# A change to a kernel

A Trainium2 kernel in raw Bass. Each change is traced through the code before it is run; then its result is given, and at the end why.

## The inputs

From the reference program:

~~~python
kernel_name = 'mk_cond_seq_d2_seqx_r8_b96f96'
~~~

The reference program's inputs, by name, type and shape:

~~~text
x: float32 [2, 512, 144]
cond_1152: float32 [2, 144]
L0_cond_ln1_w: float32 [144]
L0_cond_ln1_b: float32 [144]
L0_cond_wq: float32 [144, 144]
L0_cond_wk: float32 [144, 144]
L0_cond_wv: float32 [144, 144]
L0_cond_wo: float32 [144, 144]
L0_cond_wo_b: float32 [144]
L0_cond_ln2_w: float32 [144]
L0_cond_ln2_b: float32 [144]
L0_cond_fc1_w: float32 [144, 576]
L0_cond_fc1_b: float32 [576]
L0_cond_fc2_w: float32 [576, 144]
L0_cond_fc2_b: float32 [144]
L0_cond_ada_w: float32 [144, 864]
L0_cond_ada_b: float32 [864]
L1_cond_w_adaln: float32 [144, 864]
L1_cond_b_adaln: float32 [864]
L1_cond_w_qkv: float32 [144, 432]
L1_cond_b_qkv: float32 [432]
L1_cond_w_proj: float32 [144, 144]
L1_cond_b_proj: float32 [144]
L1_cond_w_gate: float32 [144, 4]
L1_cond_w1: float32 [4, 144, 576]
L1_cond_b1: float32 [4, 576]
L1_cond_w2: float32 [4, 576, 144]
L1_cond_b2: float32 [4, 144]
~~~

## The kernel

This version passes the check below. Parts that the changes do not touch are left out, as marked.

~~~python
import concourse.bass as bass
from concourse import mybir
from contextlib import ExitStack
fp32 = mybir.dt.float32
bf16 = mybir.dt.bfloat16
ALU = mybir.AluOpType
ACT = mybir.ActivationFunctionType
AX = mybir.AxisListType
P = 128
B, S, D = 2, 512, 144
T = S // P
C = B * T
NH, HD = 16, 9
G4 = 4
NHG = NH // G4
NPAIR = B * NH // 2
DT = D - P
NPART = 6
TR_ = NPART * DT
TB_ = TR_ + 3
HID = 4 * D
E = 4
NM0 = -(-HID // P)
NM1 = E * HID // P
# ... lines 25 to 30 left out
Q_PART = ((0, 1, 2), (3, 4), (5,))
K_PART = ((0, 3, 5), (1, 4), (2,))
def two_blocks(nc, x, cond_t, consts, ada, rows, wqkv, w_tails, wo, w1, we_tails, w2, out):
    ctx = ExitStack()
    with ctx:
# ... lines 36 to 39 left out
        A_PROB, A_KT, A_QT, A_QK = 0, 16384, 16384 + 8192, 16384 + 8192 + 4096
# ... lines 41 to 48 left out
        qk = b16(A_QK, 8192).rearrange("p (k b t h c) -> p k b t h c", k=2, b=B, t=T, h=NH)
# ... lines 50 to 52 left out
        hT = f32(o, C * P).rearrange("p (b s) -> p b s", b=B)
        o += C * P
        hR = b16(o, C * P // 2).rearrange("p (b s) -> p b s", b=B)
# ... lines 56 to 76 left out
        NW = 2 * 3 * D + HID + E
# ... lines 78 to 83 left out
        NE = E * HID
        e_src = f32(A_QT, NE)
        e_a = b16(A_QT + NE, HID // 2)
        e_b = f32(A_QT + NE + HID // 2, HID)
        e_c = b16(A_QT + NE + HID // 2 + HID, HID // 2)
        hm0 = f32(A_PROB, B * NM0 * S).rearrange("p (b m s) -> p b m s", b=B, m=NM0)
# ... lines 90 to 94 left out
        X = sb("X", [P, C, D])
        qkv = sb("qkv", [P, C, 3 * D])
        o_tok = sb("o_tok", [P, C, D])
        wq_m = sb("wq_m", [P, 2, 3 * D])
        w_tail = sb("w_tail", [P, NW], bf16)
        we_tail = sb("we_tail", [P, NE], bf16)
        w1d = sb("w1d", [P, HID])
        wog_m = sb("wog_m", [P, B, 2, D])
        wog_t = sb("wog_t", [DT, B, 2, D])
        w2g = sb("w2g", [P, B, NM0, D])
        gbias = sb("gbias", [P, B, 3, D])
        graw = we_tail[:, :].bitcast(fp32)[:, 0:3 * B * D].rearrange("p (s b d) -> p s b d", s=3, b=B)
        g_last = sb("g_last", [P, B, D])
        NC_ = (P, 4, 4, 4, NM0 + NM1, E)
        cst = sb("cst", [P, sum(NC_)])
        idf, cm, ct, pick, b1c, gate_m = [cst[:, sum(NC_[:n]):sum(NC_[:n + 1])] for n in range(6)]
        vS = sb("vS", [P, 2, T, G4, 32])
        oS = sb("oS", [P, S])
        idb = sb("idb", [P, P], bf16)
# ... lines 114 to 117 left out
        ab_m = sb("ab_m", [P, 2, 2, 2, B])
# ... lines 119 to 125 left out
        rc = sb("rc", [P, T, G4])
# ... lines 127 to 129 left out
        lw = sb("lw", [P, C, E])
# ... lines 131 to 134 left out
        oT = hT
        oTt = t_h
        ps = ctx.enter_context(nc.psum_tensor("ps", [P, 8, 512], fp32))
        psb = [ps[:, n, :].bitcast(bf16) for n in range(8)]
        TRB, PVB = 7, 6
        NAMES = """x_in0 x_in1 cond_in consts_in ada1_in adat_in adag_in adar_in gb_in wo_in w2d_in wq_in wt_in
        wt2_in w1d_in et_in one_v ones_h wt_p
        we_in out_done id_b silu_a silu_v mod_mm mod_v cb_v gate_mm gates_v gated kt_zero qk_pad vs_pad
        wt_v et_v half_set ln_stats ln_aggr ln_ve ln_y ln_z ln_zt ln_ht ln_r
        qkv_mm qkv_ev xb o_tr oT_ev oTt_ev proj_mm x_new fc1_mm gelu fc2_mm lg_mm route ln_tail gates_a bias2 moe_mm
        moe_acc fin""".split()
        s = {n: sem(n) for n in NAMES}
        AT = """st ex sm mx nstep tq tk evq evk pv oev ot on vs spv spa spp qz""".split()
        a = [{n: sem(f"{n}{l}") for n in AT} for l in range(2)]
        block = ctx.enter_context(nc.Block())
        def pos(i, k):
            q, r = divmod(k, 4)
# ... lines 152 to 164 stand in the diff
        @block.sync
        def _(sp):
            sp.dma_start(X[:, 0:T, :], x[0:S, :].rearrange("(c p) d -> p c d", p=P)).then_inc(s["x_in0"], 16)
            sp.dma_start(ada_m[:, 0:NN], ada[0:P, 0:NN]).then_inc(s["ada1_in"], 16)
            sp.dma_start(ada_t[0:DT + 1, :], ada[P:D + 1, :]).then_inc(s["adat_in"], 16)
            sp.dma_start(cst[:, :], consts).then_inc(s["consts_in"], 16)
            sp.dma_start(X[:, T:C, :], x[S:B * S, :].rearrange("(c p) d -> p c d", p=P)).then_inc(s["x_in1"], 16)
            sp.dma_start(w_src[0:TB_, 0:3 * D], w_tails[:, 0:3 * D]).then_inc(s["wt_in"], 16)
            sp.dma_start(ada_m[:, NN:NN + NG], ada[0:P, NN:NN + NG]).then_inc(s["adag_in"], 16)
            sp.dma_start(wq_m[:, :, :], wqkv.rearrange("l p f -> p l f")).then_inc(s["wq_in"], 16)
# ... lines 175 to 202 left out
        def _(pool):
# ... lines 204 to 227 left out
                        pool.tensor_tensor(wog_m[:, b, l, :], wog_m[:, 1, l, :], graw[:, 2 * l, b, :], ALU.mult).then_inc(s["gated"], 1)
                        pool.tensor_tensor(wog_t[:, b, l, :], wog_t[:, 1, l, :], graw[0:DT, 2 * l, b, :], ALU.mult).then_inc(s["gated"], 1)
                for b in range(B):
                    for n, sec in enumerate((0, 2, 1)):
                        pool.tensor_tensor(gbias[:, b, n, :], gbias[:, 1, n, :], graw[:, sec, b, :], ALU.mult).then_inc(s["gated"], 1)
# ... lines 233 to 238 left out
                        pool.tensor_tensor(w2g[0:r, b, m, :], w2g[0:r, 1, m, :], graw[0:r, 1, b, :], ALU.mult).then_inc(s["gated"], 1)
# ... lines 240 to 295 left out
        def _(act):
# ... lines 297 to 301 left out
            def modulate(n, b):
                if n == 0:
                    act.wait_ge(s["mod_v"], 6)
                elif n == 1:
                    act.wait_ge(s["mod_v"], MODV)
                act.wait_ge(s["ln_zt"], 4 * n + 2 * b + 1)
                act.activation(hT[:, b, :], ps[:, b, :], ACT.Identity,
                               scale=ab_m[:, n // 2, n % 2, 0, b:b + 1],
                               bias=ab_m[:, n // 2, n % 2, 1, b:b + 1]).then_inc(s["ln_ht"], 1)
                act.wait_ge(s["ln_zt"], 4 * n + 2 * b + 2)
                for d in (t_a, t_h):
                    act.activation(d[0:TR_, b, :], ps[0:TR_, 2 + b, :], ACT.Identity,
                                   scale=ab_t[:, n // 2, n % 2, 0, b:b + 1],
                                   bias=ab_t[:, n // 2, n % 2, 1, b:b + 1]).then_inc(s["ln_tail"], 1)
            act.wait_ge(s["wt_in"], 16)
            act.activation(w_a[0:TR_, 0:3 * D], w_src[0:TR_, 0:3 * D], ACT.Copy).then_inc(s["wt_p"], 1)
            for l in range(2):
                q = a[l]
                modulate(2 * l, 0)
                if l == 0:
                    act.wait_ge(s["wt_p"], 2)
                    act.activation(w_c[0:TR_, 0:3 * D], w_b[0:TR_, 0:3 * D], ACT.Copy).then_inc(s["wt_p"], 1)
                modulate(2 * l, 1)
                def copies(b, kq, where):
                    v4 = qkv[:, b * T:(b + 1) * T, kq * D:kq * D + G4 * HD].rearrange("p t (h d) -> p t h d", h=G4)
                    act.wait_ge(s["qkv_ev"], 8 * l + 4 * b + 4)
                    for g in where[0][1:]:
                        act.activation(qk[:, kq, b, :, 0:G4, g * HD:(g + 1) * HD], v4, ACT.Copy).then_inc(q["spa"], 1)
                    act.wait_ge(q["spv"], 8 * b + 4 * kq + 2)
# ... lines 331 to 345 stand in the diff
                        if has(i, k, peeled):
                            if j == 0 and not (peeled and 4 * i + k < 4):
                                act.wait_ge(q["pv"], 8 * i + 2 * (k - pp) - 4)
                            act.wait_ge(q["st"], 16 * i + 4 * k + j + 1)
                            act.activation(prob[:, b, 2 * pp:2 * pp + 2, j, :], ps[:, 2 * (j % 2):2 * (j % 2) + 2, :],
                                           ACT.Exp, scale=1.0 / 3.0).then_inc(q["ex"], 1)
                        if j == 0 and k % 2 == 0 and (not peeled or 4 <= 4 * i + k <= NPAIR + 2):
                            g = 2 * i + (k - 4) // 2
                            act.wait_ge(q["pv"], 4 * g + 4)
                            act.activation(oS[:, :], ps[:, PVB, :], ACT.Copy).then_inc(q["oev"], 1)
                        if j == 0 and has(i, k + 3, peeled):
                            hg3, b3, p3 = pos(i, k + 3)
                            act.wait_ge(q["tk"], 4 * i + k + 4)
# ... lines 359 to 361 left out
                            for hh in range(2):
                                act.activation(kT[64 * hh:64 * hh + 64, b3, bass.ds(4 * hg3 + 2 * p3 + hh, 1), :],
                                               psb[TRB][64 * hh:64 * hh + 64, 0:S].rearrange("p (a s) -> p a s", a=1),
                                               ACT.Copy).then_inc(q["evk"], 1)
# ... lines 366 to 395 stand in the diff
        @block.vector
        def _(v):
            def parts_of_weights(src, ta, tb, tc, dst, name, at, rows=TR_):
                v.tensor_copy(ta, src).then_inc(s[name], 1)
                v.wait_ge(s[name], at + 1)
                v.scalar_tensor_tensor(tb, ta, pick[0:rows, 2:3], src, ALU.mult, ALU.add).then_inc(s[name], 1)
                v.wait_ge(s[name], at + 2)
                v.tensor_copy(tc, tb).then_inc(s[name], 1)
                v.wait_ge(s[name], at + 3)
                v.scalar_tensor_tensor(dst, tc, pick[0:rows, 3:4], tb, ALU.mult, ALU.add).then_inc(s[name], 1)
# ... lines 406 to 416 left out
            def stats(n, b):
                for t in range(T):
                    if n == 0:
                        v.wait_ge(s[f"x_in{b}"], 16)
                    else:
                        v.wait_ge(s["x_new"], 8 * (n - 1) + b * T + t + 1)
                    v.bn_stats(st6[:, b, t, :], X[:, b * T + t, :]).then_inc(s["ln_stats"], 1)
                for t in range(T):
                    v.wait_ge(s["ln_stats"], 8 * n + 4 * b + t + 1)
                    v.bn_aggr(mv[:, b, t, :], st6[:, b, t, :]).then_inc(s["ln_aggr"], 1)
                v.wait_ge(s["ln_aggr"], 8 * n + 4 * b + 4)
                v.tensor_scalar(ln4[:, 0, b, :], mv[:, b, :, 1], EPS[n // 2], None, ALU.add).then_inc(s["ln_ve"], 1)
            def normalise(n, b):
                v.wait_ge(s["ln_y"], 2 * n + b + 1)
                for t in range(T):
                    v.tensor_scalar(z[:, b, t, 0:P], X[:, b * T + t, 0:P], mv[:, b, t, 0:1], ln4[:, 1, b, t:t + 1],
                                    ALU.subtract, ALU.mult).then_inc(s["ln_z"], 1)
                for t in range(T):
                    v.tensor_scalar(z[:, b, t, P:P + TR_].rearrange("p (g d) -> p g d", g=NPART),
                                    X[:, b * T + t, P:D].rearrange("p (g d) -> p g d", g=1).to_broadcast([P, NPART, DT]),
                                    mv[:, b, t, 0:1], ln4[:, 1, b, t:t + 1],
                                    ALU.subtract, ALU.mult).then_inc(s["ln_z"], 1)
            def tails(n, b):
                at = 6 * n + 3 * b
                v.wait_ge(s["ln_tail"], 4 * n + 2 * b + 2)
                v.scalar_tensor_tensor(t_b[0:TR_, b, :], t_a[0:TR_, b, :], pick[0:TR_, 0:1], t_h[0:TR_, b, :],
                                       ALU.mult, ALU.add).then_inc(s["ln_r"], 1)
                v.wait_ge(s["ln_r"], at + 1)
                v.tensor_copy(t_c[0:TR_, b, :], t_b[0:TR_, b, :]).then_inc(s["ln_r"], 1)
                v.wait_ge(s["ln_r"], at + 2)
                v.scalar_tensor_tensor(hR[0:TR_, b, :], t_c[0:TR_, b, :], pick[0:TR_, 1:2], t_b[0:TR_, b, :],
                                       ALU.mult, ALU.add).then_inc(s["ln_r"], 1)
# ... lines 449 to 452 left out
                    v.tensor_scalar(sc[:, n, :], ps[0:r, bank, o + (2 * n + 1) * B:o + (2 * n + 2) * B], 1.0, None, ALU.add).then_inc(s["mod_v"], 1)
                v.wait_ge(s["mod_v"], at + 2)
                for sc, ab, col, o, r in halves_:
                    v.tensor_scalar(ab[:, 0, n, 0, :], sc[:, n, :], col[0:r, 2 * n:2 * n + 1], None, ALU.mult).then_inc(s["mod_v"], 1)
                    v.scalar_tensor_tensor(ab[:, 0, n, 1, :], sc[:, n, :], col[0:r, 2 * n + 1:2 * n + 2],
                                           ps[0:r, bank, o + 2 * n * B:o + (2 * n + 1) * B], ALU.mult, ALU.add).then_inc(s["mod_v"], 1)
            def modulation1():
                for ab, o, r in ((ab_m, 0, P), (ab_t, 16, TR_)):
                    cols = ps[0:r, 3, o + 4 * B:o + 8 * B].rearrange("p (n m b) -> p n m b", n=2, m=2)
                    v.tensor_scalar(ab[:, 1, :, 0, :], cols[:, :, 1, :], 1.0, None, ALU.add).then_inc(s["mod_v"], 1)
                    v.tensor_copy(ab[:, 1, :, 1, :], cols[:, :, 0, :]).then_inc(s["mod_v"], 1)
            def split_tails(at, lo, hi):
                cs, n = slice(lo, hi), hi - lo
                parts_of_weights(w_src[0:TB_, cs], w_a[0:TB_, 0:n], w_b[0:TB_, 0:n], w_c[0:TB_, 0:n], w_tail[0:TB_, cs], "wt_v", at, TB_)
# ... lines 467 to 479 left out
            normalise(0, 1)
            v.wait_ge(s["wt_p"], 3)
            v.scalar_tensor_tensor(w_tail[0:TR_, 0:3 * D], w_c[0:TR_, 0:3 * D], pick[0:TR_, 3:4],
                                   w_b[0:TR_, 0:3 * D], ALU.mult, ALU.add).then_inc(s["wt_p"], 1)
            for l in range(2):
                q = a[l]
                if l == 0:
                    tails(0, 0)
                    tails(0, 1)
# ... lines 489 to 505 stand in the diff
                        v4 = qkv[:, b * T:(b + 1) * T, kq * D:kq * D + G4 * HD].rearrange("p t (h d) -> p t h d", h=G4)
                        r4 = spl[:, kq].rearrange("p t (h d) -> p t h d", h=G4)
                        def put(g):
                            return qk[:, kq, b, :, 0:G4, g * HD:(g + 1) * HD]
                        v.tensor_copy(put(where[0][0]), v4).then_inc(q["spv"], 1)
                        v.wait_ge(q["spv"], at + 1)
                        if b == 1:
                            v.wait_ge(q["spa"], 3 * (kq + 1))
# ... lines 514 to 518 left out
                def half(i, k, peeled):
                    n4 = 4 * i + k
                    hg1, b1, p1 = pos(i, k + 1)
                    qm = qk[:, 0, b1, :, bass.ds(4 * hg1 + 2 * p1, 2), :]
                    m1 = mx[:, (k + 1) % 2]
                    do_q = has(i, k + 1, peeled)
                    at = 16 * i + 4 * (k + 1)
# ... lines 526 to 543 stand in the diff
                                            rc[:, :, :].rearrange("p t (h o) -> p t h o", o=1).to_broadcast([P, T, G4, HD]),
                                            ALU.mult).then_inc(q["on"], 1)
                        if do_q and n == 0:
# ... lines 547 to 555 left out
                            v.wait_ge(q["nstep"], at + 3)
                            v.tensor_tensor(qm[:, :, :, MXC + 2], nmx[:, :, :], qm[:, :, :, MXC + 1], ALU.subtract).then_inc(q["nstep"], 1)
                        if do_q and n == 5:
# ... lines 559 to 593 stand in the diff
                v.memset(below[:, e, 0:e], 1.0).then_inc(s["bias2"], 1)
            v.wait_ge(s["lg_mm"], 1)
            v.tensor_copy(lg[:, :, :], ps[:, 0, 0:C * E].rearrange("p (c e) -> p c e", c=C)).then_inc(s["route"], 1)
            v.wait_ge(s["route"], 1)
            v.reduce_max(sm[:, 0, :], lg[:, :, :], AX.X).then_inc(s["moe_acc"], 1)
            v.wait_ge(s["moe_acc"], 1)
            v.tensor_tensor(lw[:, :, :], lg[:, :, :], sm[:, 0, :].rearrange("p (c o) -> p c o", o=1).to_broadcast([P, C, E]),
                            ALU.subtract).then_inc(s["route"], 1)
# ... lines 602 to 646 left out
        def _(pe):
            mm = nc.tensor.matmul
            def columns(l, n):
                bank = (4, 7, 3, 3)[2 * l + n]
                o = 0 if (l, n) == (0, 0) else NG + (2 * l + n) * NN
                for m in range(2):
                    at = (4 * l + 2 * n + m) * B
                    cs = slice(o + m * D, o + m * D + P)
                    mm(ps[:, bank, at:at + B], ada_m[:, cs], c_m[:, 4, :], start=True, stop=False)
                    mm(ps[:, bank, at:at + B], ada_t[0:DT + 1, cs], c_t[:, 4, :], start=False, stop=True)
                for m in range(2):
                    at = 16 + (4 * l + 2 * n + m) * B
                    cs = slice(o + 2 * D + m * TR_, o + 2 * D + (m + 1) * TR_)
                    mm(ps[0:TR_, bank, at:at + B], ada_m[:, cs], c_m[:, 4, :], start=True, stop=False)
                    last = mm(ps[0:TR_, bank, at:at + B], ada_t[0:DT + 1, cs], c_t[:, 4, :], start=False, stop=True)
                return last
# ... lines 663 to 665 left out
            columns(0, 0).then_inc(s["mod_mm"], 1)
            def gate_rows(lo, hi):
                pe.wait_ge(s["cb_v"], 2)
                pe.wait_ge(s["adag_in"], 16)
# ... lines 670 to 676 stand in the diff
            def transpose_z(n, b):
                pe.wait_ge(s["ln_z"], 16 * n + 8 * b + 4)
                if n == 0:
                    pe.wait_ge(s["consts_in"], 16)
                for t in range(T):
                    last = pe.transpose(ps[:, b, t * P:(t + 1) * P], z[:, b, t, 0:P], idf[:, :])
                last.then_inc(s["ln_zt"], 1)
                pe.wait_ge(s["ln_z"], 16 * n + 8 * b + 8)
                for t in range(T):
                    last = pe.transpose(ps[0:TR_, 2 + b, t * P:(t + 1) * P], z[:, b, t, P:P + TR_], idf[:, :])
                last.then_inc(s["ln_zt"], 1)
            def normed(n, b):
                pe.wait_ge(s["ln_ht"], 2 * n + b + 1)
# ... lines 690 to 719 stand in the diff
                        return
                    if not (peeled and n3 == 0):
                        pe.wait_ge(q["evk"], 12 * i + 3 * (k + 3))
                    if not (peeled and n3 < 3):
                        pe.wait_ge(q["evq"], 4 * i + k + 1)
                    if k % 2 == 1 and (not peeled or n3 >= 8):
                        pe.wait_ge(q["on"], 4 * i + 2 * ((k - 3) // 2))
                    if peeled and n3 < 4:
                        b3 = n3 // 2
                        pe.wait_ge(q["spv"], 8 * b3 + 8)
                        pe.wait_ge(q["spa"], 6 * b3 + 6)
                        if l == 1:
# ... lines 732 to 738 stand in the diff
                def ready_max(i, k, peeled):
                    if not has(i, k + 1, peeled):
                        return
                    pe.wait_ge(q["nstep"], 16 * i + 4 * (k + 1) + 4)
                    if peeled and k % 2 == 1 and k + 3 >= NPAIR:
                        pe.wait_ge(q["on"], 2 * ((k - 3) // 2))
                    pe.wait_ge(q["evk"], min(12 * i + 3 * (k + 4), 3 * NPAIR) if peeled else 12 * i + 3 * (k + 4))
                def half(i, k, peeled):
                    n4 = 4 * i + k
# ... lines 748 to 750 left out
                    hg3, b3, p3 = pos(i, k + 3)
                    odd = k % 2 == 1
# ... lines 753 to 758 left out
                    def head_outputs(m, g, u):
# ... lines 760 to 766 left out
                        if m % 2 == 0:
                            pe.wait_ge(q["ex"], 8 * g + 5 + c)
                        for h in range(G4):
                            last = mm(ps[32 * h:32 * h + 32, PVB, h0:h0 + S // 2], vS[:, u, c, h, :],
                                      prob[:, u, h, c, h0:h0 + S // 2], start=(m == 0), stop=(c == T - 1),
                                      tile_position=(0, 32 * h), skip_group_check=True)
                        if m % 2:
                            last.then_inc(q["pv"], 1)
                    for j in range(T):
                        if has(i, k + 2, peeled):
# ... lines 777 to 782 stand in the diff
                                if l == 0 and peeled and k == 0:
                                    pe.wait_ge(s["gates_a"], 3)
                                    pe.wait_ge(s["mod_v"], MODV)
# ... lines 786 to 798 stand in the diff
                        sl = 4 * odd + j
                        if sl and (not peeled or 2 + odd <= n4 <= NPAIR + 1):
                            g = 2 * i + (k - 2 - odd) // 2
# ... lines 802 to 819 stand in the diff
                            for t in range(T):
# ... lines 821 to 900 stand in the diff
                            for e in range(E):
                                if c >= 1:
                                    pe.wait_ge(s["moe_acc"], ROUTE + (c - 1) * E + e + 1)
                                else:
                                    pe.wait_ge(s["route"], 1)
                                lo, hi = e * HID, (e + 1) * HID
                                while lo < hi:
                                    m, r0 = divmod(lo, P)
                                    r1 = min(P, r0 + hi - lo)
                                    pe.wait_ge(s["gelu"], B * NM0 + b * NM1 + m + 1)
                                    last = mm(ps[:, e, 0:D],
                                              hm1[b][r0:r1, m, t * P:(t + 1) * P], w2e[r0:r1, m, :],
# ... lines 913 to 923 stand in the diff
def _lay_out(i):
    import numpy as np
    f = {k: np.asarray(v) for k, v in i.items()}
# ... lines 927 to 934 left out
        for lo in (0, 3):
# ... lines 936 to 986 left out
~~~

## The check

Each version is built for the chip and then run in the instruction-level simulator with its race detector on. The run must end, and the outputs must be finite and agree with the reference within bounds. A version can fail by a data race, a semaphore race, a deadlock, NaN or inf, wrong values, a read of memory that it has not written, or a refusal by the build. The simulator fills memory that was never written with NaN and refuses most reads of bytes that still belong to an earlier tile. The race detector takes semaphore waits and drains, with what follows from them, as order. Queue order serves between TensorE's matmuls and transposes, except in the row-tile case below; on another engine it does not order a compute instruction's write after an earlier compute instruction's read, whatever the distance. It also counts as data races, when nothing orders them, two engines on one PSUM bank and 32-partition quadrant, reads included; two matmuls from different row tiles of one tiling mode into one bank and quadrant; and two Pool instructions in which different Q7 cores both read or both write the same 16 partitions, the cores being counted from each operand's start partition. A wait on an engine's compute instruction covers its earlier compute instructions. Most reads of SBUF or PSUM bytes last written under another tensor's name are refused, padding included.

## Change 1, to the kernel above

~~~diff
--- before.py
+++ after.py
@@ -152,13 +152,15 @@
             hg = i + q
             return min(max(hg, 0), NHG - 1) if isinstance(i, int) else hg, r // 2, r % 2
         LOOP0, LOOPN = 4, 8
-        def halves(eng, half):
-            for h in range(-3, LOOP0):
+        def halves(eng, half, start, before_last=None):
+            for h in range(start, LOOP0):
                 half(0, h, True)
             with eng.Fori(0, LOOPN // 4) as i:
                 for k in range(LOOP0, LOOP0 + 4):
                     half(i, k, False)
-            for h in range(LOOP0 + LOOPN, NPAIR + 4):
+            for h in range(LOOP0 + LOOPN, NPAIR + 3):
+                if before_last and h == NPAIR + 2:
+                    before_last()
                 half(0, h, True)
         def has(i, k, peeled, lo=0):
             return not peeled or lo <= 4 * i + k < NPAIR
@@ -331,15 +333,10 @@
                     g = where[1][1]
                     act.activation(qk[:, kq, b, :, 0:G4, g * HD:(g + 1) * HD],
                                    spl[:, kq].rearrange("p t (h d) -> p t h d", h=G4), ACT.Copy).then_inc(q["spa"], 1)
-                for c in range(C):
-                    act.wait_ge(s["qkv_mm"], 8 * l + c + 1)
-                    act.activation(qkv[:, c, :], ps[:, 4 + c % 4, 0:3 * D], ACT.Copy).then_inc(s["qkv_ev"], 1)
-                    if c == 5:
-                        copies(0, 0, Q_PART)
-                    if c == 6:
-                        copies(0, 1, K_PART)
-                copies(1, 0, Q_PART)
-                copies(1, 1, K_PART)
+                def projected(lo, hi):
+                    for c in range(lo, hi):
+                        act.wait_ge(s["qkv_mm"], 8 * l + c + 1)
+                        act.activation(qkv[:, c, :], ps[:, QKV_BANK[c], 0:3 * D], ACT.Copy).then_inc(s["qkv_ev"], 1)
                 def half(i, k, peeled):
                     hg, b, pp = pos(i, k)
                     for j in range(T):
@@ -366,30 +363,43 @@
                             act.activation(qT[:, b3, bass.ds(2 * hg3 + p3, 1), :],
                                            psb[TRB][:, S:2 * S].rearrange("p (a s) -> p a s", a=1),
                                            ACT.Copy).then_inc(q["evk"], 1)
-                    if l == 0 and peeled and k == -1:
-                        for n in range(3):
-                            w = min(3, 8 - 3 * n) * D
-                            act.wait_ge(s["gate_mm"], min(3 * n + 3, 8))
-                            to = (we_tail[:, :].bitcast(fp32)[:, n * w:(n + 1) * w] if n < 2 else
-                                  g_last[:, :, :].rearrange("p b d -> p (b d)"))
-                            act.activation(to, ps[:, n, 0:w], ACT.Copy).then_inc(s["gates_a"], 1)
-                halves(act, half)
+                projected(0, T)
+                copies(0, 0, Q_PART)
+                copies(0, 1, K_PART)
+                half(0, -3, True)
+                projected(T, T + 2)
+                half(0, -2, True)
+                projected(T + 2, C)
+                copies(1, 0, Q_PART)
+                copies(1, 1, K_PART)
+                half(0, -1, True)
+                if l == 0:
+                    for n in range(3):
+                        w = min(3, 8 - 3 * n) * D
+                        act.wait_ge(s["gate_mm"], min(3 * n + 3, 8))
+                        to = (we_tail[:, :].bitcast(fp32)[:, n * w:(n + 1) * w] if n < 2 else
+                              g_last[:, :, :].rearrange("p b d -> p (b d)"))
+                        act.activation(to, ps[:, GATE_BANK[n], 0:w], ACT.Copy).then_inc(s["gates_a"], 1)
+                halves(act, half, 0)
                 for b in range(B):
                     act.wait_ge(s["o_tr"], 4 * l + 2 * b + 1)
                     act.activation(oT[:, b, :], ps[:, b, :], ACT.Copy).then_inc(s["oT_ev"], 1)
                 modulate(2 * l + 1, 0)
-                modulate(2 * l + 1, 1)
-                if l == 0:
+                if l == 0:
+                    modulate(1, 1)
                     for n in range(B * NM0):
                         b, m = divmod(n, NM0)
                         r = P if m < NM0 - 1 else HID - P * (NM0 - 1)
                         act.wait_ge(s["fc1_mm"], n + 1)
                         act.activation(hm0[0:r, b, m, :], ps[0:r, 4 + n % 4, :], ACT.Gelu, bias=b1c[0:r, m:m + 1]).then_inc(s["gelu"], 1)
                 else:
-                    act.wait_ge(s["route"], 2)
-                    act.activation(lw[:, :, :], lw[:, :, :], ACT.Exp).then_inc(s["route"], 1)
                     for n in range(B * NM1):
                         b, m = divmod(n, NM1)
+                        if n == UP0:
+                            modulate(3, 1)
+                        if n == NM1:
+                            act.wait_ge(s["route"], 2)
+                            act.activation(lw[:, :, :], lw[:, :, :], ACT.Exp).then_inc(s["route"], 1)
                         act.wait_ge(s["fc1_mm"], B * NM0 + n + 1)
                         act.activation(hm1[b][:, m, :], ps[:, 4 + n % 4, :], ACT.Gelu_apprx_tanh,
                                        bias=b1c[:, NM0 + m:NM0 + m + 1]).then_inc(s["gelu"], 1)
@@ -489,17 +499,15 @@
                     v.wait_ge(s["mod_mm"], 2)
                     modulation0(1, 6)
                     v.tensor_copy(idb[:, :], idf[:, :]).then_inc(s["id_b"], 1)
+                    v.wait_ge(s["wt_p"], 4)
+                    v.wait_ge(s["wt2_in"], 16)
+                    split_tails(0, 3 * D, NW)
                     v.wait_ge(s["silu_v"], 6)
                     v.tensor_copy(cb_m, c_m[:, 4, :].rearrange("p (b o) -> p b o", o=1).to_broadcast([P, B, P])).then_inc(s["cb_v"], 1)
                     v.tensor_copy(cb_t[0:DT + 1], c_t[:, 4, :].rearrange("p (b o) -> p b o", o=1).to_broadcast([DT + 1, B, P])).then_inc(s["cb_v"], 1)
-                    v.wait_ge(s["wt_p"], 4)
-                    v.wait_ge(s["wt2_in"], 16)
-                    split_tails(0, 3 * D, NW)
                 else:
-                    normalise(2, 1)
-                    tails(2, 0)
                     tails(2, 1)
-                for b in range(B):
+                def first_group(b):
                     v.wait_ge(s["qkv_ev"], 8 * l + 4 * b + 4)
                     for kq, where in ((0, Q_PART), (1, K_PART)):
                         at = 8 * b + 4 * kq
@@ -526,18 +534,18 @@
                     if l == 0 and peeled and k == -1:
                         v.wait_ge(s["mod_mm"], 3)
                         modulation1()
-                    do_o = k % 2 == 1 and (not peeled or 5 <= n4 <= NPAIR + 3)
-                    if do_o:
-                        hgo, bo, _ = pos(i, k - 5)
-                        g = 2 * i + (k - 5) // 2
-                        ot = ps[:, TRB, :].rearrange("p (t h c) -> p t h c", t=T, h=G4)
-                        v.wait_ge(q["ot"], g + 1)
-                        v.reciprocal(rc[:, :, :], ot[:, :, :, 0]).then_inc(q["on"], 1)
+                    do_o = k % 2 == 0 and (not peeled or 4 <= n4 <= NPAIR + 2)
                     for n in range(8):
                         if has(i, k + 2, peeled):
                             v.wait_ge(q["sm"], 32 * i + 8 * (k + 2) + n + 1)
                             v.reduce_max(mx[:, k % 2, n // 2, n % 2:n % 2 + 1], ps[:, 4 + n % 2, :], AX.X).then_inc(q["mx"], 1)
-                        if do_o and n == 0:
+                        if do_o and n == 6:
+                            hgo, bo, _ = pos(i, k - 4)
+                            g = 2 * i + (k - 4) // 2
+                            ot = ps[:, TRB, :].rearrange("p (t h c) -> p t h c", t=T, h=G4)
+                            v.wait_ge(q["ot"], g + 1)
+                            v.reciprocal(rc[:, :, :], ot[:, :, :, 0]).then_inc(q["on"], 1)
+                        if do_o and n == 7:
                             v.wait_ge(q["on"], 2 * g + 1)
                             v.tensor_tensor(o_tok[:, bo * T:(bo + 1) * T, bass.ds(hgo * (G4 * HD), G4 * HD)].rearrange("p t (h d) -> p t h d", h=G4),
                                             ot[:, :, :, 1:1 + HD],
@@ -559,35 +567,55 @@
                             v.wait_ge(q["tq"], n4 + 2)
                             v.tensor_copy(qT[:, b1, bass.ds(2 * hg1 + p1, 1), :],
                                           psb[TRB][:, 0:S].rearrange("p (a s) -> p a s", a=1)).then_inc(q["evq"], 1)
-                halves(v, half)
-                for b in range(B):
+                first_group(0)
+                half(0, -3, True)
+                half(0, -2, True)
+                first_group(1)
+                if l == 0:
+                    v.wait_ge(s["mod_mm"], 3)
+                    modulation1()
+                def tail_heads(b):
                     v.wait_ge(s["o_tr"], 4 * l + 2 * b + 2)
                     v.tensor_copy(oTt[0:DT, b, :], ps[0:DT, 2 + b, :]).then_inc(s["oTt_ev"], 1)
-                for b in range(B):
+                def projected(b):
                     for c in range(b * T, (b + 1) * T):
                         v.wait_ge(s["proj_mm"], 8 * l + c + 1)
                         v.wait_ge(s["xb"], 16 * l + c + 1)
-                        v.tensor_tensor(X[:, c, :], ps[:, 4 + c % 4, 0:D], X[:, c, :], ALU.add).then_inc(s["x_new"], 1)
-                    stats(2 * l + 1, b)
-                for b in range(B):
-                    normalise(2 * l + 1, b)
-                for b in range(B):
-                    tails(2 * l + 1, b)
-                if l == 0:
-                    v.wait_ge(s["et_in"], 16)
-                    v.wait_ge(s["gated"], GATED)
-                    for e in range(E):
-                        cs = slice(e * HID, (e + 1) * HID)
-                        parts_of_weights(e_src[0:TR_, cs], e_a[0:TR_], e_b[0:TR_], e_c[0:TR_], we_tail[0:TR_, cs], "et_v", 4 * e)
-                        v.wait_ge(s["et_v"], 4 * e + 4)
-                    for b in range(B):
+                        v.tensor_tensor(X[:, c, :], ps[:, 4 + 2 * b + c % 2, 0:D], X[:, c, :], ALU.add).then_inc(s["x_new"], 1)
+                halves(v, half, -1, lambda: tail_heads(0))
+                n = 2 * l + 1
+                projected(0)
+                stats(n, 0)
+                tail_heads(1)
+                projected(1)
+                normalise(n, 0)
+                stats(n, 1)
+                tails(n, 0)
+                normalise(n, 1)
+                tails(n, 1)
+                if l == 0:
+                    def expert_tails(lo, hi):
+                        for e in range(lo, hi):
+                            cs = slice(e * HID, (e + 1) * HID)
+                            if e:
+                                v.wait_ge(s["et_v"], 4 * e)
+                            parts_of_weights(e_src[0:TR_, cs], e_a[0:TR_], e_b[0:TR_], e_c[0:TR_], we_tail[0:TR_, cs], "et_v", 4 * e)
+                    def mlp_out(b):
                         for c in range(b * T, (b + 1) * T):
                             v.wait_ge(s["fc2_mm"], c + 1)
                             v.wait_ge(s["xb"], 8 + c + 1)
-                            v.tensor_tensor(X[:, c, :], ps[:, 4 + (c + 2) % 4, 0:D], X[:, c, :], ALU.add).then_inc(s["x_new"], 1)
-                        stats(2, b)
-                        if b == 0:
-                            normalise(2, 0)
+                            v.tensor_tensor(X[:, c, :], ps[:, 1 + 2 * (c % 2), 0:D], X[:, c, :], ALU.add).then_inc(s["x_new"], 1)
+                    v.wait_ge(s["et_in"], 16)
+                    v.wait_ge(s["gated"], GATED)
+                    expert_tails(0, 3)
+                    mlp_out(0)
+                    stats(2, 0)
+                    expert_tails(3, E)
+                    normalise(2, 0)
+                    tails(2, 0)
+                    mlp_out(1)
+                    stats(2, 1)
+                    normalise(2, 1)
             v.memset(below[:, :, :], 0.0).then_inc(s["bias2"], 1)
             for e in range(1, E):
                 v.wait_ge(s["bias2"], e)
@@ -670,7 +698,7 @@
                 for n in range(lo, hi):
                     g, b = divmod(n, B)
                     cs = slice(NN + g * D, NN + (g + 1) * D)
-                    to = ps[:, n // 3, (n % 3) * D:(n % 3 + 1) * D]
+                    to = ps[:, GATE_BANK[n // 3], (n % 3) * D:(n % 3 + 1) * D]
                     mm(to, cb_m[:, b, :], ada_m[:, cs], start=True, stop=False)
                     last = mm(to, cb_t[0:DT + 1, b, :], ada_t[0:DT + 1, cs], start=False, stop=True)
                 last.then_inc(s["gate_mm"], hi - lo)
@@ -690,30 +718,37 @@
                 pe.wait_ge(s["ln_r"], 3 * (2 * n + b + 1))
             for l in range(2):
                 q = a[l]
-                transpose_z(2 * l, 0)
-                transpose_z(2 * l, 1)
-                if l == 0:
+                if l == 0:
+                    transpose_z(0, 0)
+                    transpose_z(0, 1)
                     pe.wait_ge(s["adar_in"], 16)
                     columns(0, 1).then_inc(s["mod_mm"], 1)
                     pe.wait_ge(s["wq_in"], 16)
                     pe.wait_ge(s["wt_p"], 4)
                     pe.wait_ge(s["mod_v"], 6)
                 else:
-                    pe.wait_ge(s["x_new"], 16)
+                    pe.wait_ge(s["gelu"], B * NM0)
                     pe.wait_ge(s["ones_h"], 1)
-                for c in range(C):
-                    b, t = divmod(c, T)
-                    normed(2 * l, b)
-                    if c >= 4:
-                        pe.wait_ge(s["qkv_ev"], 8 * l + c - 3)
-                    if l == 0 and c == 3:
-                        pe.wait_ge(s["mod_v"], 12)
-                    mm(ps[:, 4 + c % 4, 0:3 * D], hT[:, b, t * P:(t + 1) * P], wq_m[:, l, :], start=True, stop=False)
+                def project(lo, hi):
                     kr = TB_ if l else TR_
-                    mm(ps[:, 4 + c % 4, 0:3 * D], hR[0:kr, b, t * P:(t + 1) * P],
-                       w_tail[0:kr, 3 * D * l:3 * D * (l + 1)], start=False, stop=True).then_inc(s["qkv_mm"], 1)
-                if l == 0:
+                    for c in range(lo, hi):
+                        b, t = divmod(c, T)
+                        normed(2 * l, b)
+                        if l == 0 and c == 3:
+                            pe.wait_ge(s["mod_v"], 12)
+                        if c >= T:
+                            pe.wait_ge(s["qkv_ev"], 8 * l + max(4, c - 1))
+                        to = ps[:, QKV_BANK[c], 0:3 * D]
+                        mm(to, hT[:, b, t * P:(t + 1) * P], wq_m[:, l, :], start=True, stop=False)
+                        mm(to, hR[0:kr, b, t * P:(t + 1) * P],
+                           w_tail[0:kr, 3 * D * l:3 * D * (l + 1)], start=False, stop=True).then_inc(s["qkv_mm"], 1)
+                project(0, T)
+                if l == 0:
+                    normed(0, 1)
                     columns(1, 0)
+                    columns(1, 1).then_inc(s["mod_mm"], 1)
+                else:
+                    transpose_z(2, 1)
                 def ready_kq(i, k, peeled):
                     n3 = 4 * i + k + 3
                     if not has(i, k + 3, peeled):
@@ -732,7 +767,7 @@
                             pe.wait_ge(q["qz"], 1)
                         else:
                             pe.wait_ge(s["qk_pad"], 2)
-                        pe.wait_ge(s["qkv_ev"], 8 * l + 8)
+                        pe.wait_ge(s["qkv_ev"], 8 * l + 4 * b3 + 4)
                         pe.wait_ge(s["id_b"], 1)
                     else:
                         pe.wait_ge(q["spp"], 14 * (2 * i + (k + 3) // 2 - 1))
@@ -777,6 +812,15 @@
                             if j == 0:
                                 pe.wait_ge(q["evk"], 12 * i + 3 * (k + 3))
                             score_for_max(j, 0)
+                        if j == 3 and not odd and (not peeled or 4 <= n4 <= NPAIR + 2):
+                            g = 2 * i + (k - 4) // 2
+                            pe.wait_ge(q["evq"], min(n4 + 2, NPAIR) if peeled else n4 + 2)
+                            if peeled and n4 >= NPAIR:
+                                pe.wait_ge(q["on"], 2 * g)
+                            pe.wait_ge(q["oev"], g + 1)
+                            for t in range(T):
+                                last = pe.transpose(ps[:, TRB, t * P:(t + 1) * P], oS[:, t * P:(t + 1) * P], idf[:, :])
+                            last.then_inc(q["ot"], 1)
                         if has(i, k, peeled):
                             if j == 0:
                                 pe.wait_ge(q["evq"], n4 + 1)
@@ -786,13 +830,25 @@
                             if not (peeled and n4 == 0 and j < 2):
                                 pe.wait_ge(q["ex"], 16 * i + 4 * k + j - 1)
                             for hh in range(2):
+                                if j == 0 and hh == 1:
+                                    ready_kq(i, k, peeled)
                                 last = mm(ps[:, 2 * (j % 2) + hh, :],
                                           kT[:, b, bass.ds(4 * hg + 2 * pp + hh, 1), j * P:(j + 1) * P],
                                           qT[:, b, bass.ds(2 * hg + pp, 1), :], start=True, stop=True)
                             last.then_inc(q["st"], 1)
+                        if j == 0 and has(i, k + 3, peeled):
+                            if not has(i, k, peeled):
+                                ready_kq(i, k, peeled)
+                            for w, kq in ((0, 1), (1, 0)):
+                                for t in range(T):
+                                    last = pe.transpose(psb[TRB][:, w * S + t * P:w * S + (t + 1) * P],
+                                                        qk[:, kq, b3, t, bass.ds(4 * hg3 + 2 * p3, 2), :], idb[:, :])
+                            last.then_inc(q["tk"], 1)
+                        if l == 0 and peeled and k in (-2, -1):
+                            gate_rows(4 * (k + 2) + j, 4 * (k + 2) + j + 1)
+                        if peeled and k == -2 and j in (1, 2):
+                            project(T + 1 + j, T + 2 + j)
                         if has(i, k + 2, peeled):
-                            if j == 0:
-                                ready_kq(i, k, peeled)
                             if j == 2:
                                 ready_max(i, k, peeled)
                             score_for_max(j, 1)
@@ -802,18 +858,6 @@
                             u = ((k - 2 - odd) // 2) % 2
                             for m in ((6, 7) if sl == 7 else (sl - 1,)):
                                 head_outputs(m, g, u)
-                        if j == 0 and has(i, k + 3, peeled):
-                            if not has(i, k + 2, peeled):
-                                ready_kq(i, k, peeled)
-                            for w, kq in ((0, 1), (1, 0)):
-                                for t in range(T):
-                                    last = pe.transpose(psb[TRB][:, w * S + t * P:w * S + (t + 1) * P],
-                                                        qk[:, kq, b3, t, bass.ds(4 * hg3 + 2 * p3, 2), :], idb[:, :])
-                            last.then_inc(q["tk"], 1)
-                            if l == 0 and peeled and k == -3:
-                                columns(1, 1).then_inc(s["mod_mm"], 1)
-                        if l == 0 and peeled and k in (-2, -1):
-                            gate_rows(4 * (k + 2) + j, 4 * (k + 2) + j + 1)
                         if j == 2 and has(i, k + 1, peeled):
                             if not has(i, k + 2, peeled):
                                 ready_max(i, k, peeled)
@@ -821,80 +865,90 @@
                                 last = pe.transpose(psb[TRB][:, t * P:(t + 1) * P],
                                                     qk[:, 0, b1, t, bass.ds(4 * hg1 + 2 * p1, 2), :], idb[:, :])
                             last.then_inc(q["tq"], 1)
-                        if j == 3 and not odd and (not peeled or 4 <= n4 <= NPAIR + 2):
-                            g = 2 * i + (k - 4) // 2
-                            pe.wait_ge(q["evq"], min(n4 + 2, NPAIR) if peeled else n4 + 2)
-                            if peeled and n4 >= NPAIR:
-                                pe.wait_ge(q["on"], 2 * g)
-                            pe.wait_ge(q["oev"], g + 1)
-                            for t in range(T):
-                                last = pe.transpose(ps[:, TRB, t * P:(t + 1) * P], oS[:, t * P:(t + 1) * P], idf[:, :])
-                            last.then_inc(q["ot"], 1)
-                halves(pe, half)
-                pe.wait_ge(q["on"], 16)
-                for b in range(B):
+                def transpose_heads(b):
+                    if b == 0:
+                        pe.wait_ge(q["ex"], 4 * NPAIR)
+                    pe.wait_ge(q["on"], 14 + 2 * b)
                     for t in range(T):
                         last = pe.transpose(ps[:, b, t * P:(t + 1) * P], o_tok[:, b * T + t, 0:P], idf[:, :])
                     last.then_inc(s["o_tr"], 1)
                     for t in range(T):
                         last = pe.transpose(ps[0:DT, 2 + b, t * P:(t + 1) * P], o_tok[:, b * T + t, P:D], idf[:, :])
                     last.then_inc(s["o_tr"], 1)
-                pe.wait_ge(s["gated"], 8)
-                for c in range(C):
-                    b, t = divmod(c, T)
+                def project_heads(b):
                     pe.wait_ge(s["oT_ev"], 2 * l + b + 1)
                     pe.wait_ge(s["oTt_ev"], 2 * l + b + 1)
-                    if c >= 4:
-                        pe.wait_ge(s["x_new"], 16 * l + c - 3)
-                    mm(ps[:, 4 + c % 4, 0:D], oT[:, b, t * P:(t + 1) * P], wog_m[:, b, l, :], start=True, stop=False)
-                    mm(ps[:, 4 + c % 4, 0:D], oTt[0:DT, b, t * P:(t + 1) * P], wog_t[:, b, l, :],
-                       start=False, stop=True).then_inc(s["proj_mm"], 1)
+                    for c in range(b * T, (b + 1) * T):
+                        t = c % T
+                        if t >= 2:
+                            pe.wait_ge(s["x_new"], 16 * l + c - 1)
+                        to = ps[:, 4 + 2 * b + c % 2, 0:D]
+                        mm(to, oT[:, b, t * P:(t + 1) * P], wog_m[:, b, l, :], start=True, stop=False)
+                        mm(to, oTt[0:DT, b, t * P:(t + 1) * P], wog_t[:, b, l, :],
+                           start=False, stop=True).then_inc(s["proj_mm"], 1)
+                half(0, -3, True)
+                project(T, T + 2)
+                halves(pe, half, -2, lambda: transpose_heads(0))
+                pe.wait_ge(s["gated"], 8)
+                project_heads(0)
+                transpose_heads(1)
+                project_heads(1)
                 transpose_z(2 * l + 1, 0)
-                transpose_z(2 * l + 1, 1)
-                if l == 0:
+                if l == 0:
+                    transpose_z(1, 1)
                     pe.wait_ge(s["w1d_in"], 16)
                     pe.wait_ge(s["wt_v"], 4)
-                    for n in range(B * NM0):
-                        b, m = divmod(n, NM0)
-                        r = P if m < NM0 - 1 else HID - P * (NM0 - 1)
+                    def mlp_up(b):
                         normed(1, b)
-                        pe.wait_ge(s["x_new"], 8)
-                        if n >= 4:
-                            pe.wait_ge(s["gelu"], n - 3)
-                        mm(ps[0:r, 4 + n % 4, :], w1d[:, m * P:m * P + r], hT[:, b, :], start=True, stop=False)
-                        mm(ps[0:r, 4 + n % 4, :], w_tail[0:TR_, 6 * D + m * P:6 * D + m * P + r], hR[0:TR_, b, :],
-                           start=False, stop=True).then_inc(s["fc1_mm"], 1)
-                    pe.wait_ge(s["gated"], GATED)
-                    for c in range(C):
-                        b, t = divmod(c, T)
-                        pe.wait_ge(s["gelu"], max(NM0 * (b + 1), min(NM0 + 2 + c, B * NM0)))
-                        if c >= 4:
-                            pe.wait_ge(s["x_new"], 8 + c - 3)
+                        if b == 0:
+                            pe.wait_ge(s["x_new"], 8)
                         for m in range(NM0):
+                            n = b * NM0 + m
                             r = P if m < NM0 - 1 else HID - P * (NM0 - 1)
-                            last = mm(ps[:, 4 + (c + 2) % 4, 0:D], hm0[0:r, b, m, t * P:(t + 1) * P], w2g[0:r, b, m, :],
-                                      start=(m == 0), stop=(m == NM0 - 1))
-                        last.then_inc(s["fc2_mm"], 1)
+                            if n >= 4:
+                                pe.wait_ge(s["gelu"], n - 3)
+                            mm(ps[0:r, 4 + n % 4, :], w1d[:, m * P:m * P + r], hT[:, b, :], start=True, stop=False)
+                            mm(ps[0:r, 4 + n % 4, :], w_tail[0:TR_, 6 * D + m * P:6 * D + m * P + r], hR[0:TR_, b, :],
+                               start=False, stop=True).then_inc(s["fc1_mm"], 1)
+                    def mlp_down(b):
+                        pe.wait_ge(s["gated"], GATED)
+                        normed(1, 1)
+                        for c in range(b * T, (b + 1) * T):
+                            t = c % T
+                            if c >= 2:
+                                pe.wait_ge(s["x_new"], 8 + c - 1)
+                            for m in range(NM0):
+                                r = P if m < NM0 - 1 else HID - P * (NM0 - 1)
+                                if t == 0:
+                                    pe.wait_ge(s["gelu"], NM0 * b + m + 1)
+                                last = mm(ps[:, 1 + 2 * (c % 2), 0:D], hm0[0:r, b, m, t * P:(t + 1) * P], w2g[0:r, b, m, :],
+                                          start=(m == 0), stop=(m == NM0 - 1))
+                            last.then_inc(s["fc2_mm"], 1)
+                    mlp_up(0)
+                    mlp_down(0)
+                    mlp_up(1)
+                    transpose_z(2, 0)
+                    mlp_down(1)
                 else:
-                    for c in range(C):
-                        b, t = divmod(c, T)
-                        normed(3, b)
-                        normed(3, 1)
-                        mm(ps[:, 0, c * E:(c + 1) * E], hT[:, b, t * P:(t + 1) * P], gate_m[:, :], start=True, stop=False)
-                        last = mm(ps[:, 0, c * E:(c + 1) * E], hR[0:TR_, b, t * P:(t + 1) * P],
-                                  w_tail[0:TR_, 6 * D + HID:NW], start=False, stop=True)
-                    last.then_inc(s["lg_mm"], 1)
                     pe.wait_ge(s["we_in"], 48)
                     pe.wait_ge(s["et_v"], 4 * E)
                     pe.wait_ge(s["x_new"], 24)
-                    def up(b):
-                        for m in range(NM1):
+                    def up(b, lo, hi):
+                        for m in range(lo, hi):
                             n = b * NM1 + m
+                            normed(3, b)
                             if n >= 4:
                                 pe.wait_ge(s["gelu"], B * NM0 + n - 3)
                             mm(ps[:, 4 + n % 4, :], w1e[:, m * P:(m + 1) * P], hT[:, b, :], start=True, stop=False)
                             mm(ps[:, 4 + n % 4, :], we_tail[0:TR_, m * P:(m + 1) * P], hR[0:TR_, b, :],
                                start=False, stop=True).then_inc(s["fc1_mm"], 1)
+                    def gate_logits():
+                        for c in range(C):
+                            b, t = divmod(c, T)
+                            mm(ps[:, 0, c * E:(c + 1) * E], hT[:, b, t * P:(t + 1) * P], gate_m[:, :], start=True, stop=False)
+                            last = mm(ps[:, 0, c * E:(c + 1) * E], hR[0:TR_, b, t * P:(t + 1) * P],
+                                      w_tail[0:TR_, 6 * D + HID:NW], start=False, stop=True)
+                        last.then_inc(s["lg_mm"], 1)
                     def down(b):
                         for c in range(b * T, (b + 1) * T):
                             t = c % T
@@ -913,11 +967,19 @@
                                               start=(lo == e * HID), stop=(lo + r1 - r0 == hi))
                                     lo += r1 - r0
                                 last.then_inc(s["moe_mm"], 1)
-                    up(0)
+                    up(0, 0, 2)
+                    transpose_z(3, 1)
+                    up(0, 2, UP0 + 4)
+                    normed(3, 1)
+                    gate_logits()
+                    up(0, UP0 + 4, NM1)
                     down(0)
-                    up(1)
+                    up(1, 0, NM1)
                     down(1)
 GATED = 8 + 6 + 2 * NM0
+UP0 = 2
+QKV_BANK = (4, 5, 6, 7, 6, 1, 6, 1)
+GATE_BANK = (0, 2, 1)
 MODV = 16
 ROUTE = 1 + 3 * E + 7
 _INS = ["x", "cond_t", "consts", "ada", "rows", "wqkv", "w_tails", "wo", "w1", "we_tails", "w2"]
~~~

### Trace

1. Hunks in order.
 - `halves`: takes `start` and `before_last`; the last half becomes 18 (`NPAIR + 3` exclusive).
 - Act: `projected(lo, hi)` with `QKV_BANK`; gate copies move out of `half`, with `GATE_BANK`; `modulate(3,1)` and the route Exp move into the gelu loop.
 - Vector: `split_tails` before `cb_v`; `first_group(b)`; head normalisation moves to even halves at n=6,7; `modulation1()` is called before `halves`; `tail_heads`, `projected`, `expert_tails` and `mlp_out` are reordered, on banks 4 to 7 and 1/3.
 - PE: gate banks, `project`, `columns(1,1)` moved earlier, `ready_kq` with `qkv_ev` 4*b3+4, `ot` moved within j=3, `tk` moved, `transpose_heads`, `mlp_up`, `mlp_down`, `up`, `gate_logits`.

2. Does dropping half 19 lose work? Act's `oev` runs up to `4 * i + k <= NPAIR + 2`, that is 18. PE `head_outputs` ends at n4=17, and `ot` at 18. Vector's do_o is now even with `n4 <= NPAIR + 2`, group (18-4)//2 = 7. All eight groups finish by half 18, giving `on`=16.

3. Can vector n=6 and PE j=3 block each other? PE at j=3 issues `score_for_max(3, 0)`, then waits `evq` n4+2, given by vector at n=5 of that half. Vector at n=6 reduces, then waits `ot` g+1; at n=7 it waits for sm of `score_for_max(3, 1)`, which PE issues after `ot`. There is no cycle. Next writer of bank 7 at k=5: `on` >= 4i+2, which group 0 of half 4 gives. At k=13, `ready_max` asks `on` 10, and group 4 at half 12 gives 10. At k=16 `on` 12 is asked. Bank 7 is protected.

4. QKV banks: (4,5,6,7,6,1,6,1). Chunk 4 reuses bank 6 after `qkv_ev` 8l+4; chunk 6 asks 5 (chunk 4 copied); chunk 7 asks 6 (chunk 5 copied). Bank 1 earlier held the transposed z of b=1, read by Act; `normed(2l, 1)` covers it. Half -3 writes bank 7 after `qkv_ev` 4, which covers chunk 3. Gate bank 1 is first written at k=-1, j=2, after `ready_kq` asked `qkv_ev` 8. Bank 0 and bank 2 were read by modulate(0,0), which `normed` covers. These places are ordered.

5. Order of starts. Act: projected(0,4), copies(0), half -3, projected(4,6), half -2, projected(6,8), copies(1), half -1. PE: project(0,4), half -3, project(4,6), half -2 holding chunks 6 and 7 at j=1,2. Act's half -2 needs `tk` 2, issued at PE's half -2, j=0, before those chunks; PE's needs `evk` 3 from Act's half -3. Vector's half -2 precedes `first_group(1)`, which needs `qkv_ev` 8; PE reaches chunk 7 without that. No deadlock appears.

6. Does `modulation1()` now run twice? New lines after `first_group(1)`:
 `if l == 0:` / `v.wait_ge(s["mod_mm"], 3)` / `modulation1()`.
 Then comes `halves(v, half, -1, ...)`. Its first call is half(0, -1, True), and inside `half` the lines
 `if l == 0 and peeled and k == -1:` / `v.wait_ge(s["mod_mm"], 3)` / `modulation1()`
 stand as unchanged diff context. Both calls execute in layer 0. `mod_v` goes 12, 16, 20 where `MODV = 16`.

7. Does the repeat damage values? The source is `ps[0:r, 3, o + 4 * B:o + 8 * B]`. Bank 3 is next written at PE half 0, j=1. PE there has waited `evq` >= 1, incremented by vector in half -1 at n=5, after the second call, so the wait covers its reads. The data are the same, so the values repeat. Waits on `mod_v` 16 are met after the first call; the later readers of layer 1's `ab` come much later. No wrong values follow.

8. Are the two calls' writes ordered? The first call writes `ab_m[:, 1, :, 0, :]`, `ab_m[:, 1, :, 1, :]`, and the same in `ab_t`, with increments to 13..16. The second call writes the same four ranges, to 17..20. Between them the vector queue has only Python assignments of `half` and `v.wait_ge(s["mod_mm"], 3)`, already satisfied by PE before the first call. No `v.wait_ge(s["mod_v"], ...)` and no drain lie between. Nothing that PE or Act signalled in between depends on `mod_v` 13 to 16 and is waited on by vector before the repeat. Does queue order serve? Among compute instructions the check accepts it only between TensorE's matmuls and transposes, the row-tile case apart, and takes waits and drains, with what follows from them, as order. The Trainium skill's Vector engine page says its DRAIN between operations is a start-to-start gap and not a visibility fence. The kernel follows the same view for write after write: `below` is set to zero, then `v.wait_ge(s["bias2"], e)` precedes each `memset(below[:, e, 0:e], 1.0)`. The repeated writes therefore form an unordered write-write pair on one engine, on every schedule.

9. Remaining: `transpose_heads(0)` waits `ex` 64 and `on` 14, which covers the b=0 groups up to g=6 and Act's score reads of banks 0 and 2. Vector's `tail_heads(0)` stands before half 18, matching PE. `project_heads(0)` on banks 4/5 waits `x_new` c-1 from t=2. For b=1, bank 7 follows `on` 16, and bank 6 follows `oev` 8 through `ot`.

10. MLP: `mlp_down` on banks 1/3 follows `normed(1, 1)`, so Act's reads there have ended; c=2 waits `x_new` 9. `transpose_z(2, 0)` uses banks 0/2, already copied. Vector's `tails(2, 0)` needs modulate(2,0), which Act reaches after its ten gelus, and PE issues mlp_up(1) beforehand without needing vector's later work. No cycle. `expert_tails` waits `et_v` 4e before reusing `e_a`.

11. Last MLP: Act reaches modulate(3,1) at n=2; PE has issued two `up` chunks and then `transpose_z(3, 1)`, so both move. `gate_logits` follows `normed(3, 1)`. The route Exp at n=NM1 comes after gelu 18 of b=0, which `down(0)` needs first. No block. Where the arena's `z` and `hm1` lie is left out; nothing printed contradicts them.

12. The certain finding is step 8: layer-0 `modulation1()` issued twice with no wait between overlapping writes. Values and progress survive it, so the forecast is a data race in `ab_m`/`ab_t`. The remaining doubt is whether the detector counts same-engine writes that repeat one range.

Verdict before the run: it fails with a data race (chance of passing: 27 in 100).

### Result

The version failed with a data race.

~~~text
RaceCondition: Single-core race (core 0)
WRITE(ab_m) without proper synchronization with prior op WRITE(ab_m) which is DVE instruction #94, but this WRITE is only synchronized with DVE instructions through #92.
Prior Instruction I-1930 : DVE TensorScalarPtr wait:S[mod_mm]>=3 out=[dt.float32@ab_m_set+8:[[16, 128], [4, 2], [1, 2]]] in=[dt.float32@ps_set+1546:[[4096, 128], [4, 2], [1, 2]], 1] op0=AluOpType.add reverse0=False op1=AluOpType.bypass reverse1=False apply_transpose=False is_tensor_scalar_addr=False is_scalar_tensor_tensor=False is_tensor_tensor_scan=False negate_second_output=False  update:S[mod_v]++1
Current Instruction I-1935 : DVE TensorScalarPtr wait:S[mod_mm]>=3 out=[dt.float32@ab_m_set+8:[[16, 128], [4, 2], [1, 2]]] in=[dt.float32@ps_set+1546:[[4096, 128], [4, 2], [1, 2]], 1] op0=AluOpType.add reverse0=False op1=AluOpType.bypass reverse1=False apply_transpose=False is_tensor_scalar_addr=False is_scalar_tensor_tensor=False is_tensor_tensor_scan=False negate_second_output=False  update:S[mod_v]++1
~~~

## Trying a fix

Step 8 found this fault: DVE instructions I-1930 and I-1935 are the first writes of two `modulation1()` calls to `ab_m`, and the second is synchronized only through #92, short of #94. One call must go. The copy inside `half` is the leftover of the change's hoist, so the hoisted one stays and `mod_v` ends at `MODV`.

~~~diff
--- before.py
+++ after.py
@@ -532,7 +532,4 @@
                     do_q = has(i, k + 1, peeled)
                     at = 16 * i + 4 * (k + 1)
-                    if l == 0 and peeled and k == -1:
-                        v.wait_ge(s["mod_mm"], 3)
-                        modulation1()
                     do_o = k % 2 == 0 and (not peeled or 4 <= n4 <= NPAIR + 2)
                     for n in range(8):
~~~

With one call left, layer 1's columns of `ab_m` and `ab_t` are written once and `mod_v` stops at 16. The remaining call still stands before Vector's half -1, so the reads of bank 3 precede the `evq` that PE awaits. No wait asks more than 16 in the printed lines. The risk is a second fault in the many reordered phases, above all where arena offsets are left out; the traced bank handovers make it the smaller weight. Chance of passing: 84 in 100.

The patched version passed the check.

The run confirms that one `modulation1()` call before Vector's half -1 is enough for the check; the patched version was not run on a chip. The patch cures the fault: the duplicate writes are gone, no wait was added, and nothing of the change is given up. The words "One call must go" are too strict: a Vector wait for `mod_v` 16 before the repeat would also order the writes, with the needless repeat kept. Deleting the hoisted pair instead would leave the call at the same point of Vector's stream. No run tested either. The pass does not prove each reordered hunk alone.

## Why change 1 failed

The rule that decides the case is that two writes of one range on the vector engine need a wait or a drain between them. The check text states queue order's limit for a write after an earlier read; the message extends it to these two writes. Before the change, `modulation1()` had one call site, inside `half`, reached once in layer 0.

On the chip, judged from the code, both calls read unchanged bank 3 columns and write identical bytes. The printed waits on `mod_v` ask at most 16, so a count of 20 releases nothing wrongly. Here only the checker objects.

The trace in hindsight. The forecast was right, and steps 6 and 8 decided it. The message settles the doubt in step 12, whether same-engine writes of one range are counted. Step 11 leaves the places of `z` and `hm1` open because those lines are left out; the failing run does not settle that, but the patched version passed with the same layout.

To carry over. When a change moves a helper call, check that the old call site is gone; a repeat on the Vector engine with no wait or drain between overlapping writes is reported as a race even when the bytes are identical.
